# A change to a kernel

A Trainium2 kernel in raw Bass. Each change is traced through the code before it is run; then its result is given, and at the end why.

## The inputs

From the reference program:

~~~python
kernel_name = 'mk_gnn_ffn_d4_gnn_r32_4947c1'
~~~

The reference program's inputs, by name, type and shape:

~~~text
x: float32 [3125, 256]
src: int32 [50000]
dst: int32 [50000]
edge_weight: float32 [50000]
node_vec: float32 [3125]
L0_gnn_W: float32 [256, 256]
L0_ffn_gate_w: float32 [256, 8]
L0_ffn_gate_b: float32 [8]
L0_ffn_w1: float32 [8, 256, 1024]
L0_ffn_b1: float32 [8, 1024]
L0_ffn_w2: float32 [8, 1024, 256]
L0_ffn_b2: float32 [8, 256]
L1_gnn_W: float32 [3, 256, 256]
L1_gnn_b: float32 [3, 256]
L1_ffn_Wr: float32 [256, 8]
L1_ffn_W1s: float32 [256, 1024]
L1_ffn_b1s: float32 [1024]
L1_ffn_W2s: float32 [1024, 256]
L1_ffn_b2s: float32 [256]
L1_ffn_W1p: float32 [8, 256, 1024]
L1_ffn_b1p: float32 [8, 1024]
L1_ffn_W2p: float32 [8, 1024, 256]
L1_ffn_b2p: float32 [8, 256]
L2_gnn_W: float32 [256, 256]
L2_gnn_b: float32 [256]
L2_gnn_gamma: float32 [256]
L2_gnn_beta: float32 [256]
L2_ffn_router_w1: float32 [256, 128]
L2_ffn_router_b1: float32 [128]
L2_ffn_router_w2: float32 [128, 6]
L2_ffn_router_b2: float32 [6]
L2_ffn_expert_w1: float32 [6, 256, 256]
L2_ffn_expert_b1: float32 [6, 256]
L2_ffn_expert_w2: float32 [6, 256, 256]
L2_ffn_expert_b2: float32 [6, 256]
L2_ffn_expert_w3: float32 [6, 256, 256]
L2_ffn_expert_b3: float32 [6, 256]
L3_gnn_gat_w: float32 [256, 256]
L3_gnn_gat_a_src: float32 [4, 64]
L3_gnn_gat_a_tgt: float32 [4, 64]
L3_gnn_gat_b: float32 [256]
L3_gnn_ln_local_g: float32 [256]
L3_gnn_ln_local_b: float32 [256]
L3_gnn_ln_global_g: float32 [256]
L3_gnn_ln_global_b: float32 [256]
L3_gnn_ln2_g: float32 [256]
L3_gnn_ln2_b: float32 [256]
L3_gnn_in_proj_w: float32 [512, 256]
L3_gnn_conv_w: float32 [256, 4]
L3_gnn_conv_b: float32 [256]
L3_gnn_x_proj_w: float32 [48, 256]
L3_gnn_dt_proj_w: float32 [256, 16]
L3_gnn_dt_proj_b: float32 [256]
L3_gnn_A_log: float32 [256, 16]
L3_gnn_D_param: float32 [256]
L3_gnn_out_proj_w: float32 [256, 256]
L3_gnn_wl: float32 [256, 256]
L3_gnn_wg: float32 [256, 256]
L3_gnn_ff1_w: float32 [512, 256]
L3_gnn_ff1_b: float32 [512]
L3_gnn_ff2_w: float32 [256, 512]
L3_gnn_ff2_b: float32 [256]
L3_ffn_W1: float32 [256, 1024]
L3_ffn_b1: float32 [1024]
L3_ffn_Wg: float32 [1024, 8]
L3_ffn_bg: float32 [8]
L3_ffn_Wd: float32 [8, 1024, 256]
L3_ffn_bd: float32 [8, 256]
~~~

## The kernel

This version passes the check below. Parts that the changes do not touch are left out, as marked.

~~~python
from contextlib import ExitStack
import concourse.bass as bass
from concourse import mybir
ALU = mybir.AluOpType
ACT = mybir.ActivationFunctionType
F32 = mybir.dt.float32
BF16 = mybir.dt.bfloat16
I32 = mybir.dt.int32
U32 = mybir.dt.uint32
AX_X = mybir.AxisListType.X
RMAX = bass.bass_isa.ReduceOp.max
P = 128
N_NODES = 3125
D = 256
KD = D // P
NT = (N_NODES + P - 1) // P
NP = NT * P
LAST = N_NODES - (NT - 1) * P
G = 5
NG = NT // G
N_EDGES = 50000
EP, EC = 125, 400
SLOT_TILES = (N_EDGES + NT * (P - 1)) // P
RING = 16
HALF = RING // 2
ST = (SLOT_TILES + RING - 1) // RING * RING
SP_ = ST + RING
# ... lines 28 to 30 left out
MAX_BLOCKS = 48
HEADS, STATES, TAPS, RANK = 4, 16, 4, 16
CH = 400
NCH = NP // CH
TC = 640
NTC = NP // TC
STEP = RING // 2
STEPS = ST // STEP
ROW = D + HEADS
DEAD = NP - 1
PARTS = 3
ds, ts = bass.ds, bass.ts
# ... lines 43 to 45 left out
    def __init__(self, nc, name):
        self.nc, self.name, self.ctx, self.nums = nc, name, ExitStack(), []
        self.free = {kind: iter(numbers) for kind, numbers in SEMAPHORES.items()}
    def __enter__(self):
        return self
    def sem(self, name, kind="engine"):
        s = self.ctx.enter_context(self.nc.semaphore(f"{self.name}_{name}", next(self.free[kind])))
        self.nums.append(s.num)
        return s
    def sems(self, name, n, kind="engine"):
        return [self.sem(f"{name}{i}", kind) for i in range(n)]
    def row_dmas(self, n, each):
        return [RowDma(self.nc, j, each) for j in range(n)]
    def sb(self, name, shape, dt=F32):
        return self.ctx.enter_context(self.nc.sbuf_tensor(f"{self.name}_{name}", shape, dt))
    def ps(self, name, shape, dt=F32):
        return self.ctx.enter_context(self.nc.psum_tensor(f"{self.name}_{name}", shape, dt))
# ... lines 63 to 68 left out
class RowDma:
    values = {}
    def __init__(self, nc, j, each):
        self.sem = nc.row_dma[j]
        self.start = self.values.get(j, 0)
        self.values[j] = self.start + each
    def wait(self, eng, count):
        eng.wait_ge(self.sem, self.start + count)
class Chain:
    def __init__(self, eng, sem):
        self.eng, self.sem, self.n = eng, sem, 0
    def __call__(self, ins):
        self.n += 1
        ins.then_inc(self.sem, 1)
        self.eng.wait_ge(self.sem, self.n)
def load_constants(nc, k, x):
    with Phase(nc, "init") as ph:
        ld, dv, gp = ph.sems("ld", 2, "hardware"), ph.sem("dv"), ph.sem("gp")
# ... lines 87 to 90 left out
            def _(sp):
                sp.dma_start(k.x[:, 0:NT - 1, :], x[0:(NT - 1) * P, :].rearrange("(t p) d -> p t d", p=P)).then_inc(ld[0], 16)
                sp.wait_ge(dv, 1)
                sp.dma_start(k.x[0:LAST, NT - 1, :], x[(NT - 1) * P:N_NODES, :]).then_inc(ld[1], 16)
                sp.wait_ge(ld[0], 16)
                sp.wait_ge(ld[1], 16)
# ... lines 97 to 125 left out
GROUP = 5
def sort_edges(nc, k, src, dst, weight, by_src, by_dst, rec, xbuf, noise, vrow_dram, table, eps=1e-5):
    with Phase(nc, "es") as ph:
        ld, filled, back = ph.sems("ld", 3, "hardware"), ph.sem("filled", "hardware"), ph.sem("back", "hardware")
        cleared, stored = ph.sem("cleared", "hardware"), ph.sems("stored", G, "hardware")
        nld, vst, vld = ph.sem("nld", "hardware"), ph.sem("vst", "hardware"), ph.sem("vld", "hardware")
        placed, passed = [RowDma(nc, RING + h, 8 * EC) for h in range(2)], ph.sem("passed")
# ... lines 133 to 135 left out
        valued, vturned, rooted, root, rowed, measured, moved_on = (ph.sem(n) for n in ("valued", "vturned", "rooted", "root", "rowed", "stats", "onward"))
# ... lines 137 to 152 left out
        earlier, tied = ph.sb("earlier", [P, P]), ph.sb("tied", [P, P])
        below, upto, ties = (ph.sb(n, [P, NT]) for n in ("below", "upto", "ties"))
        st, stage = ph.sb("st", [P, NT, 6]), ph.sb("stage", [P, G, D])
        mean, var, dif, rstd = (ph.sb(n, [P, NT]) for n in ("mean", "var", "dif", "rstd"))
        pt, pown, ppos = ph.ps("pt", [P, 2, 512]), ph.ps("pown", [P, 512]), ph.ps("ppos", [P, 512])
        pdeg, pval, pturn = ph.ps("pdeg", [P, 2, 512]), ph.ps("pval", [P, 512]), ph.ps("pturn", [P, 512])
        vrow, less = k.t[:, 0, :], k.t[:, 1, :]
        groups = EC // GROUP
# ... lines 161 to 189 left out
            def _(g):
                g.wait_ge(filled, 16)
                g.wait_ge(slots, 1)
                for c in range(EC):
                    if c % HALF == 0 and c >= RING:
                        placed[c // HALF % 2].wait(g, 16 * HALF * (c // RING))
                        g.sem_inc(passed, 1)
                    g.indirect_dma_start(rec, bass.IndirectOffsetOnAxis(ap=tgt[:, c:c + 1], axis=0), recs[:, c, :], None).then_inc(placed[c // HALF % 2].sem, 16)
# ... lines 198 to 389 left out
def normalise(nc, name, k, scale=None, table=None, keep=False, dest=None, eps=1e-5, spill=None):
    with Phase(nc, name) as ph:
        dve, root, ready = ph.sem("dve"), ph.sem("root"), ph.sem("ready")
        tdone, evac, stored = ph.sems("tdone", G), ph.sems("evac", G), ph.sems("stored", G, "hardware")
        st = ph.sb("st", [P, NT, 6])
        mean, var, dif, rstd = (ph.sb(n, [P, NT]) for n in ("mean", "var", "dif", "rstd"))
        stage = ph.sb("stage", [P, G, D])
        pt = ph.ps("pt", [P, G, 512])
        spilled = ph.sem("spilled", "hardware")
# ... lines 399 to 432 left out
            def _(a):
                a.wait_ge(dve, NT + 7)
                a.activation(rstd[:, :], var[:, :], ACT.Sqrt).then_inc(root, 1)
                if dest is not None:
                    with a.Fori(0, NG) as i:
                        for j in range(G):
                            a.wait_ge(tdone[j], i + 1)
                            a.copy(dest[:, :, ds((i * G + j) * P, P)], pt[:, j, 0:D].rearrange("p (k n) -> p k n", k=KD)).then_inc(evac[j], 1)
# ... lines 441 to 452 left out
                def _(sp):
                    sp.dma_start(spill, k.x).then_inc(spilled, 16)
                    sp.wait_ge(spilled, 16)
            if table is not None:
                @b.sync
                def _(sp):
                    with sp.Fori(0, NG) as i:
                        for j in range(G):
                            sp.wait_ge(ready, i * G + j + 1)
                            sp.dma_start(table[ds((i * G + j) * P, P), 0:D], stage[:, j, :]).then_inc(stored[j], 16)
                    for s in stored:
                        sp.wait_ge(s, 16 * NG)
# ... lines 465 to 467 left out
def aggregate(nc, name, k, lists, table, acc, clear):
    gi, kl, wl, own = lists
    iters = ST // RING
    with Phase(nc, name) as ph:
        staged, landed, passed = ph.sem("staged"), ph.row_dmas(RING, 16 * iters), ph.sem("passed")
        oh_ready, summed, added = ph.sem("oh"), ph.sem("summed"), ph.sem("added")
        ix = ph.sb("ix", [P, RING], U32)
        rows, oh = ph.sb("rows", [P, RING, D]), ph.sb("oh", [P, RING, P])
        NB = 4
# ... lines 477 to 479 left out
            def _(g):
                with g.Fori(0, iters) as i:
                    for j in range(RING):
                        if j % HALF == 0:
                            g.wait_ge(staged, 2 * i + j // HALF + 1)
                            g.sem_inc(passed, 1)
                        g.indirect_dma_start(rows[:, j, :], None, table,
                                             bass.IndirectOffsetOnAxis(ap=ix[:, j:j + 1], axis=0)).then_inc(landed[j].sem, 16)
# ... lines 488 to 528 left out
def transform(nc, name, k, acc, w, mode, bias=None, table=None):
    with Phase(nc, name) as ph:
        ld, inn, mul, fin, passed = ph.sems("ld", 2, "hardware"), ph.sems("inn", G), ph.sems("mul", G), ph.sem("fin"), ph.sem("passed")
        free, ready = ph.sems("free", G), ph.sem("ready")
        tdone, evac, stored = ph.sems("tdone", G), ph.sem("evac"), ph.sems("stored", G, "hardware")
        wsb = ph.sb("w", [P, KD, D])
        ast = ph.sb("ast", [P, G, KD, P])
        tmp, out = ph.sb("tmp", [P, G, D]), ph.sb("out", [P, G, D])
        bb = ph.sb("bb", [P, D])
        pz = ph.ps("pz", [P, G, 512])
# ... lines 539 to 618 left out
BLOCK = 2 * P
# ... lines 620 to 624 left out
def logits(nc, name, k, hidden, w, bias, E, lg, act=None, w_in=None, b_in=None):
    C = NP // NG
    H = C // 2
    FT = hidden // P
    MB = min(4, 2 * FT)
    with Phase(nc, name) as ph:
        ld = ph.sem("ld", "hardware")
        mid, mid_act = ph.sem("mid"), ph.sem("mid_act")
        passed = ph.sem("passed")
        mul, evac, tr, put = ph.sem("mul"), ph.sem("evac"), ph.sem("tr"), ph.sem("put")
        wsb, bsb = ph.sb("w", [P, FT, E]), ph.sb("b", [E, 1])
        lst = ph.sb("lst", [E, C])
        pl, pt = ph.ps("pl", [P, 2, 512]), ph.ps("pt", [P, 512])
# ... lines 638 to 644 left out
            def _(sp):
                sp.dma_start(wsb[:, :, :], w.rearrange("(f p) e -> p f e", p=P)).then_inc(ld, 16)
                if bias is not None:
                    sp.dma_start(bsb[:, :], bias.rearrange("(e a) -> e a", a=1)).then_inc(ld, 16)
                if w_in is not None:
                    sp.dma_start(win[:, :, :], w_in.rearrange("(k p) f -> p k f", p=P)).then_inc(ld, 16)
                    sp.dma_start(bin_[:, :], b_in).then_inc(ld, 16)
# ... lines 652 to 693 left out
            def _(v):
                with v.Fori(0, NG) as i:
                    v.wait_ge(tr, i + 1)
                    v.tensor_copy(lg[:, ds(i * G, G), :], pt[:, 0:G * E].rearrange("p (t e) -> p t e", e=E)).then_inc(put, 1)
# ... lines 698 to 711 left out
class SharedExpert:
    HALF = G * P // 2
# ... lines 714 to 719 left out
        self.ph, self.py = ph.ps("sh_ph", [P, 2, 512]), ph.ps("sh_py", [P, 2, 512])
        self.ld, self.raised, self.bent, self.given, self.added, self.biased = (
            ph.sem("sh_ld", "hardware"), ph.sem("sh_raised"), ph.sem("sh_bent"), ph.sem("sh_given"), ph.sem("sh_added"), ph.sem("sh_biased"))
    def load(self, sp):
        w1, b1, w2, b2 = self.weights
        sp.dma_start(self.w1[:, :, :], w1.rearrange("(k p) f -> p k f", p=P)).then_inc(self.ld, 16)
        sp.dma_start(self.b1[:, :], b1).then_inc(self.ld, 16)
        sp.dma_start(self.w2[:, :, :], w2.rearrange("(f p) n -> p f n", p=P)).then_inc(self.ld, 16)
        sp.dma_start(self.b2[:, :], b2.partition_broadcast(P)).then_inc(self.ld, 16)
    def begin(self, pe):
        pe.wait_ge(self.ld, 64)
# ... lines 731 to 768 left out
def route(nc, name, k, lg, E, kind, xbuf, nblocks, share=None, size=BLOCK):
    C = {"capacity": 1, "top1": 1, "shared": 2, "soft2": 2}[kind]
    EE = E
# ... lines 772 to 779 left out
        before, tot, incl = (ph.sb(n, [P, N, EE]) for n in ("before", "tot", "incl"))
        nb_i, nb, endb, startb = ph.sb("nb_i", [P, EE], I32), ph.sb("nb", [P, EE]), ph.sb("endb", [P, EE]), ph.sb("startb", [P, EE])
# ... lines 782 to 894 left out
                def _(sp):
                    sh.load(sp)
            @b.gpsimd
            def _(g):
                g.wait_ge(ready, 1)
                for t in range(NT):
                    for q in range(C):
                        g.indirect_dma_start(xbuf, bass.IndirectOffsetOnAxis(ap=tgt_u[:, q * NT + t:q * NT + t + 1], axis=0),
                                             k.y[:, t, :], None).then_inc(placed.sem, 16)
                placed.wait(g, 16 * N)
def expert_blocks(nc, name, k, xbuf, ybuf, nblocks, hidden, last, size=BLOCK):
# ... lines 906 to 908 left out
    NB, NR = 4, size // P
# ... lines 910 to 915 left out
    with Phase(nc, name) as ph:
        loaded, once, xloaded = ph.sems("loaded", 2, "hardware"), ph.sem("once", "hardware"), ph.sems("xloaded", 2, "hardware")
        xt_done, xt_copied = ph.sems("xt_done", 2), ph.sems("xt_copied", 2)
        hmul, hact, ymul, ydone = ph.sem("hmul"), ph.sem("hact"), ph.sem("ymul"), ph.sem("ydone")
        stored, passed = ph.row_dmas(2, 16 * (nblocks // 2)), ph.sem("passed")
        xb, xt = ph.sb("xb", [P, 2, NR, D]), ph.sb("xt", [P, 2, KD, size])
        ws, bs = [], []
        for q, (w, _, _) in enumerate(hidden):
# ... lines 924 to 928 left out
        ys = ph.sb("ys", [P, 2, NR, D])
        pt, phid, py = ph.ps("pt", [P, 2, 512]), ph.ps("phid", [P, NB, 512]), ph.ps("py", [P, 2, 512])
        iters = nblocks // 2
        with nc.Block() as b:
# ... lines 933 to 993 left out
            def _(a):
# ... lines 995 to 1000 left out
                def block(i, s, more):
                    B = i * 2 + s
                    a.wait_ge(loaded[s], 16 * n_ld * i + 16 * n_ld)
                    for l, (kt, ft) in enumerate(dims):
                        sl = s if hidden[l][0].shape[0] > 1 else 0
                        for f in range(ft):
                            a.wait_ge(hmul, B * NF + offs[l] + f + 1)
                            a.activation(hs[l][:, f, :], phid[:, (offs[l] + f) % NB, 0:size], hidden[l][2],
                                         bias=bs[l][:, sl, f:f + 1]).then_inc(hact, 1)
# ... lines 1010 to 1018 left out
            def _(v):
                v.sem_inc(ydone, 2)
                with v.Fori(0, iters) as i:
                    for s in range(2):
                        stored[s].wait(v, 16 * i)
                        v.wait_ge(loaded[s], 16 * n_ld * i + 16 * n_ld)
                        for n in range(NR):
                            v.wait_ge(ymul, (i * 2 + s) * NR + n + 1)
                            v.tensor_tensor(ys[:, s, n, :], py[:, (s * NR + n) % 2, 0:D], bls[:, s, :], ALU.add).then_inc(ydone, 1)
            @b.gpsimd
            def _(g):
                with g.Fori(0, iters) as i:
                    for s in range(2):
                        B = i * 2 + s
                        g.wait_ge(ydone, B * NR + NR + 2)
                        g.sem_inc(passed, 1)
                        g.dma_start(ybuf[ds(B * size, size), :].rearrange("(n p) d -> p n d", p=P), ys[:, s, :, :]).then_inc(stored[s].sem, 16)
                for s in stored:
                    s.wait(g, 16 * iters)
def combine(nc, name, k, ybuf, C):
    with Phase(nc, name) as ph:
        staged, landed, added, passed = ph.sem("staged"), ph.row_dmas(G, 16 * C * NG), ph.sem("added"), ph.sem("passed")
        ix, rows = ph.sb("ix", [P, G], U32), ph.sb("rows", [P, G, D])
        with nc.Block() as b:
            @b.gpsimd
            def _(g):
                with g.Fori(0, C * NG) as i:
                    for j in range(G):
                        g.wait_ge(staged, i * G + j + 1)
                        g.sem_inc(passed, 1)
                        g.indirect_dma_start(rows[:, j, :], None, ybuf, bass.IndirectOffsetOnAxis(ap=ix[:, j:j + 1], axis=0)).then_inc(landed[j].sem, 16)
            @b.vector
            def _(v):
                for j in range(G):
                    v.tensor_copy(ix[:, j:j + 1], k.back[:, j:j + 1]).then_inc(staged, 1)
                for q in range(C):
                    with v.Fori(0, NG) as i:
                        for j in range(G):
                            xt = k.x[:, ds(i * G + j, 1), :].rearrange("p a d -> p (a d)")
                            n = q * NT + i * G + j
                            landed[j].wait(v, 16 * i + 16 * q * NG + 16)
                            v.wait_ge(added, n)
                            v.scalar_tensor_tensor(xt, rows[:, j, :], k.coef[:, ds(i * G + j + q * NT, 1)], xt, ALU.mult, ALU.add).then_inc(added, 1)
                            v.wait_ge(added, n + 1)
                            v.tensor_copy(ix[:, j:j + 1], k.back[:, ds(i * G + j + q * NT + G, 1)]).then_inc(staged, 1)
def degrees(nc, k):
    with Phase(nc, "deg") as ph:
        d, r = ph.sem("d"), ph.sem("r")
        with nc.Block() as b:
            @b.vector
            def _(v):
                v.tensor_scalar(k.dinv[:, :], k.deg_in[:, :], 1.0, None, ALU.add).then_inc(d, 1)
                v.wait_ge(r, 1)
                v.reciprocal(k.dinv[:, :], k.dinv[:, :]).then_inc(d, 1)
            @b.scalar
# ... lines 1074 to 1079 stand in the diff
        gm, bt, mean, var = (ph.sb(n, [P, D]) for n in ("gm", "bt", "mean", "var"))
        sq = ph.sb("sq", [P, G, D])
        tmp, zero, cleared = ph.sb("tmp", [P, G, D]), ph.sb("zero", [P, D]), ph.sem("cleared")
        pm = ph.ps("pm", [P, 2, 512])
        with nc.Block() as b:
            @b.sync
            def _(sp):
                sp.dma_start(gm[:, :], gamma.partition_broadcast(P)).then_inc(ld, 16)
                sp.dma_start(bt[:, :], beta.partition_broadcast(P)).then_inc(ld, 16)
            @b.tensor
            def _(pe):
                pe.matmul(pm[:, 0, 0:D], k.ones[:, :], k.y[:, 0, :], start=True, stop=False)
                with pe.Fori(0, NG - 1) as i:
# ... lines 1093 to 1109 left out
            def _(v):
                c = Chain(v, dve)
                v.memset(zero[:, :], 0.0).then_inc(cleared, 1)
                v.wait_ge(summed, 1)
                c(v.tensor_scalar(mean[:, :], pm[:, 0, 0:D], 1.0 / N_NODES, None, ALU.mult))
                with v.Fori(0, NG) as i:
                    for j in range(G):
                        yt = k.y[:, ds(i * G + j, 1), :].rearrange("p a d -> p (a d)")
                        v.tensor_tensor(yt, yt, mean[:, :], ALU.subtract).then_inc(centred, 1)
                v.wait_ge(summed, 1 + NT)
                c(v.tensor_scalar(var[:, :], pm[:, 1, 0:D], 1.0 / N_NODES, eps, ALU.mult, ALU.add))
                v.wait_ge(root, 1)
# ... lines 1122 to 1125 left out
                with v.Fori(0, NG) as i:
                    at = n + i * G * 3
                    v.wait_ge(dve, at)
                    for j in range(G):
                        v.tensor_tensor(tmp[:, j, :], k.y[:, ds(i * G + j, 1), :].rearrange("p a d -> p (a d)"), var[:, :], ALU.mult).then_inc(dve, 1)
# ... lines 1131 to 1146 left out
def affine_norm(nc, name, k, src, gain, bias, dest, add, eps=1e-5, refill=None):
    with Phase(nc, name) as ph:
        ld, dve, root = ph.sem("ld", "hardware"), ph.sem("dve"), ph.sem("root")
        filled = ph.sem("filled", "hardware")
        st = ph.sb("st", [P, NT, 6])
        mean, var, dif, rstd = (ph.sb(n, [P, NT]) for n in ("mean", "var", "dif", "rstd"))
        gb, bb, tmp = ph.sb("gb", [P, D]), ph.sb("bb", [P, D]), ph.sb("tmp", [P, G, D])
        with nc.Block() as b:
            @b.sync
            def _(sp):
                sp.dma_start(gb[:, :], gain.partition_broadcast(P)).then_inc(ld, 16)
                sp.dma_start(bb[:, :], bias.partition_broadcast(P)).then_inc(ld, 16)
                if refill is not None:
                    sp.dma_start(k.x, refill).then_inc(filled, 16)
                    sp.wait_ge(filled, 16)
            @b.vector
            def _(v):
# ... lines 1164 to 1180 left out
                with v.Fori(0, NG) as i:
                    rows = [dest[:, ds(i * G + j, 1), :].rearrange("p a d -> p (a d)") for j in range(G)]
# ... lines 1183 to 1198 left out
            def _(a):
                a.wait_ge(dve, NT + 7)
                a.activation(rstd[:, :], var[:, :], ACT.Sqrt).then_inc(root, 1)
def turn(nc, name, k, dest, rows=None, table=None):
    with Phase(nc, name) as ph:
        staged, tdone, evac = ph.sem("staged"), ph.sems("tdone", G), ph.sems("evac", G)
        landed = ph.sems("landed", G, "hardware")
        stage = ph.sb("stage", [P, G, D])
        pt = ph.ps("pt", [P, G, 512])
# ... lines 1208 to 1210 left out
                def _(sp):
                    with sp.Fori(0, NG) as i:
                        for j in range(G):
                            sp.wait_ge(tdone[j], i)
                            sp.dma_start(stage[:, j, :], table[ds((i * G + j) * P, P), :]).then_inc(landed[j], 16)
            else:
                @b.vector
                def _(v):
                    with v.Fori(0, NG) as i:
                        for j in range(G):
                            v.wait_ge(tdone[j], i)
                            v.tensor_copy(stage[:, j, :], rows[:, ds(i * G + j, 1), :].rearrange("p a d -> p (a d)")).then_inc(staged, 1)
# ... lines 1223 to 1235 left out
            def _(a):
                with a.Fori(0, NG) as i:
                    for j in range(G):
                        a.wait_ge(tdone[j], i + 1)
                        a.copy(dest[:, :, ds((i * G + j) * P, P)], pt[:, j, 0:D].rearrange("p (k n) -> p k n", k=KD)).then_inc(evac[j], 1)
def turn_back(nc, name, k, src, rows):
    with Phase(nc, name) as ph:
        staged, tdone, evac = ph.sem("staged"), ph.sems("tdone", G), ph.sems("evac", G)
        stage = ph.sb("stage", [P, G, KD, P])
        pt = ph.ps("pt", [P, G, 512])
        with nc.Block() as b:
            @b.scalar
            def _(a):
                with a.Fori(0, NG) as i:
                    for j in range(G):
                        a.wait_ge(tdone[j], i)
                        a.copy(stage[:, j, :, :], src[:, :, ds((i * G + j) * P, P)]).then_inc(staged, 1)
# ... lines 1253 to 1262 left out
            def _(v):
                with v.Fori(0, NG) as i:
                    for j in range(G):
                        v.wait_ge(tdone[j], i + 1)
                        v.tensor_copy(rows[:, ds(i * G + j, 1), :].rearrange("p a d -> p (a d)"), pt[:, j, 0:D]).then_inc(evac[j], 1)
def gate_rows(nc, k, zs, kept):
    with Phase(nc, "gz") as ph:
        landed, used, asked = ph.sems("landed", 2, "hardware"), ph.sem("used"), ph.sem("asked")
# ... lines 1271 to 1274 left out
            def _(a):
                with a.Fori(0, NCH // 2) as i:
                    for s in range(2):
                        a.wait_ge(landed[s], 16 * i + 16)
                        a.activation(z[:, s, :, :], z[:, s, :, :], ACT.Silu).then_inc(silu, 1)
# ... lines 1280 to 1290 left out
            def _(v):
                v.sem_inc(used, 2)
                with v.Fori(0, NCH // 2) as i:
                    for s in range(2):
                        v.wait_ge(silu, 2 * i + s + 1)
                        t = k.t[:, :, ds((2 * i + s) * CH, CH)]
                        v.tensor_tensor(t, t, z[:, s, :, :], ALU.mult).then_inc(used, 1)
def fetch_rows(nc, k, table):
    with Phase(nc, "fr") as ph:
        landed = ph.row_dmas(G, 16 * NG)
        staged, passed, added = ph.sem("staged"), ph.sem("passed"), ph.sem("added")
        ix, rows = ph.sb("ix", [P, G], U32), ph.sb("rows", [P, G, D])
        with nc.Block() as b:
            @b.gpsimd
            def _(g):
                with g.Fori(0, NG) as i:
                    for j in range(G):
                        g.wait_ge(staged, i * G + j + 1)
                        g.sem_inc(passed, 1)
                        g.indirect_dma_start(rows[:, j, :], None, table, bass.IndirectOffsetOnAxis(ap=ix[:, j:j + 1], axis=0)).then_inc(landed[j].sem, 16)
# ... lines 1311 to 1322 left out
        ld, dve, act = ph.sem("ld", "hardware"), ph.sem("dve"), ph.sem("act")
        bb, inv, low = ph.sb("bb", [P, D]), ph.sb("inv", [P, NT, HEADS]), ph.sb("low", [P, NT, D])
# ... lines 1325 to 1330 left out
            def _(sp):
                sp.dma_start(bb[:, :], bias.partition_broadcast(P)).then_inc(ld, 16)
# ... lines 1333 to 1362 left out
            def _(pe):
                pe.wait_ge(risen, 1)
                pe.matmul(pb[:, 0:NT], k.ones[0:1, :], gap[:, :], start=True, stop=True).then_inc(told, 1)
            @b.scalar
            def _(a):
                a.wait_ge(begun, 7)
                a.activation(gap[:, :], gap[:, :], ACT.Exp).then_inc(powered, 1)
                a.wait_ge(dve, 5 + HEADS)
                a.activation(low[:, :, :], low[:, :, :], ACT.Exp).then_inc(act, 1)
def gate_and_feed(nc, k, t2, wl, wg, w1, b1, w2, b2):
    KH = 2 * KD
    with Phase(nc, "gf") as ph:
        ld = ph.sem("ld", "hardware")
# ... lines 1376 to 1379 left out
        gate, dif, hid = ph.sb("gate", [P, KD, CH]), ph.sb("dif", [P, KD, CH]), ph.sb("hid", [P, KH, CH])
# ... lines 1381 to 1383 left out
            def _(sp):
                for dst, w in ((wls, wl), (wgs, wg), (w1s, w1), (w2s, w2)):
                    sp.dma_start(dst[:, :, :], w.rearrange("(k p) n -> p k n", p=P)).then_inc(ld, 16)
                sp.dma_start(b1s[:, :], b1).then_inc(ld, 16)
                sp.dma_start(b2s[:, :], b2).then_inc(ld, 16)
# ... lines 1389 to 1467 left out
        self.k, self.table, self.kl_rows, self.ag = k, table, kl_rows, ag
        self.gi, self.kl, _, self.own = lists
        self.landed = ph.row_dmas(2, 16 * STEP * (STEPS // 2))
# ... lines 1471 to 1473 left out
        self.weighed, self.summed, self.added, self.chain, self.passed, self.asked, self.went = (ph.sem("at_" + n) for n in ("weighed", "summed", "added", "chain", "passed", "asked", "went"))
        self.ix = ph.sb("at_ix", [P, 2, STEP], U32)
        self.rows, self.oh = ph.sb("at_rows", [P, RING, ROW]), ph.sb("at_oh", [P, RING, P])
# ... lines 1477 to 1533 left out
    def add(self, v, d, h, tiles, which=range(STEP)):
# ... lines 1535 to 1567 left out
        tiles = load_tiles(pe, self.pe_registers, self.own, s * STEP)
# ... lines 1569 to 1608 left out
def project_heads(nc, k, w, heads, lists, table, xs, kl_rows):
    W = D + 2 * HEADS
    kl = lists[1]
    with Phase(nc, "tg") as ph:
        ld, mul, ready, done, passed = ph.sem("ld", "hardware"), ph.sem("mul"), ph.sem("ready"), ph.sem("done"), ph.sem("passed")
        stored, spilled, dve, turned, cast = ph.sems("stored", G, "hardware"), ph.sem("spilled", "hardware"), ph.sem("dve"), ph.sem("turned"), ph.sem("cast")
        placed = ph.row_dmas(1, 16 * NT)[0]
        wsb, head, prod = ph.sb("w", [P, KD, W]), ph.sb("head", [P, 2, D]), ph.sb("prod", [P, KD, 2, D])
        out, dead, klt = ph.sb("out", [P, G, ROW]), ph.sb("dead", [P, 1]), ph.sb("klt", [P, 4, P], BF16)
        pz, pk = ph.ps("pz", [P, G, 512]), ph.ps("pk", [P, 4, P])
# ... lines 1619 to 1635 left out
            def _(g):
                for t in range(NT):
                    g.indirect_dma_start(xs, bass.IndirectOffsetOnAxis(ap=k.rank[:, t:t + 1], axis=0), k.y[:, t, :], None).then_inc(placed.sem, 16)
                placed.wait(g, 16 * NT)
# ... lines 1640 to 1680 left out
def mamba_and_attention(nc, k, w, lists, kl_rows, drams):
    xs, zs, bc, table, y_kept = drams
# ... lines 1683 to 1687 left out
    with Phase(nc, "mx") as ph:
# ... lines 1689 to 1691 left out
        stage = work[:, 0:G * D].rearrange("p (j d) -> p j d", j=G)
# ... lines 1693 to 1715 left out
        with nc.Block() as b:
# ... lines 1717 to 1771 left out
            def _(g):
                ga.gather(g)
# ... lines 1774 to 1857 left out
            def _(a):
# ... lines 1859 to 1912 left out
                def keep(pair, state, s):
# ... lines 1914 to 1930 left out
            def _(v):
# ... lines 1932 to 1989 left out
                def multiply(pair, c, s):
                    for o in range(KD):
                        v.wait_ge(b_landed[s], 16 * pair + 16)
                        v.wait_ge(summed, (pair * 2 + s) * KD + o + 1)
                        v.tensor_tensor(dbx[:, s, o, :], xc[:, o, ds(c * TC, TC)], bb[:, s, :], ALU.mult).then_inc(multiplied, 1)
                def scan(pair, state, s):
                    for o in range(KD):
# ... lines 1997 to 2000 left out
                        v.tensor_tensor_scan(da[:, s, o, :], da[:, s, o, :], dbx[:, s, o, :], last[:, o, ds(state, 1)], ALU.mult, ALU.add).then_inc(scanned, 1)
# ... lines 2002 to 2006 left out
                with v.Fori(0, NTC) as t:
                    with v.Fori(0, STATES // 4) as n:
                        for p in range(2):
# ... lines 2010 to 2013 left out
                            multiply(pair, t, 0)
                            scan(pair, n * 4 + p * 2, 0)
                            outputs(pair, 0)
                            tiles = ga.tiles(v, *before)
                            ga.add(v, *before, tiles, FIRST)
                            multiply(pair, t, 1)
                            scan(pair, n * 4 + p * 2 + 1, 1)
                            ga.add(v, *before, tiles, REST)
                            ga.scores(v, d + N0, p)
                            outputs(pair, 1)
                            ga.rise(v, d + N0, p)
                            ga.pick(v, d + N0, p)
                    v.wait_ge(closed, 2 * KD * t + 2 * KD)
                    for o in range(KD):
                        y = k.t[:, o, ds(t * TC, TC)].rearrange("p (a n) -> p a n", a=2)
# ... lines 2029 to 2035 stand in the diff
    with ExitStack() as ctx:
# ... lines 2037 to 2043 stand in the diff
        transform(nc, "tm", k, k.t, w("out_proj_w"), "rows", table=ys)
        k.x, k.y = k.y, k.x
        k.rows = sb("rows", [P, NT, D])
        local_rows(nc, k, by_dst, w("gat_b"))
        affine_norm(nc, "nl", k, k.rows, w("ln_local_g"), w("ln_local_b"), k.rows, False, refill=x_kept)
        turn(nc, "tl", k, k.t, rows=k.rows)
        fetch_rows(nc, k, ys)
        affine_norm(nc, "ng", k, k.rows, w("ln_global_g"), w("ln_global_b"), k.rows, False)
        with nc.sbuf_tensor("t2", [P, KD, NP], F32) as t2:
            turn(nc, "tt", k, t2, rows=k.rows)
            gate_and_feed(nc, k, t2, w("wl"), w("wg"), w("ff1_w"), w("ff1_b"), w("ff2_w"), w("ff2_b"))
        turn_back(nc, "tb", k, k.t, k.y)
        affine_norm(nc, "n2g", k, k.y, w("ln2_g"), w("ln2_b"), k.x, True)
class Keep:
    pass
def program(nc, a, out):
    k = Keep()
    with ExitStack() as ctx:
        def sb(name, shape, dt=F32):
            return ctx.enter_context(nc.sbuf_tensor(name, shape, dt))
# ... lines 2064 to 2070 left out
        k.ident, k.before, k.ones, k.onesmask = (sb(n, [P, P]) for n in ("ident", "before", "ones", "onesmask"))
        k.iota, k.onerow = sb("iota", [P, SP_]), sb("onerow", [P, EC])
        k.pnum, k.pnum_i, k.lastmask = sb("pnum", [P, 1]), sb("pnum_i", [P, 1], I32), sb("lastmask", [P, 1])
        k.dinv, k.deg_in, k.deg_out = sb("dinv", [P, NT]), sb("deg_in", [P, NT]), sb("deg_out", [P, NT])
        by_src = (sb("s_gi", [P, SP_], U32), sb("s_kl", [P, SP_]), sb("s_wl", [P, SP_]), sb("s_own", [1, SP_], I32))
        by_dst = (sb("d_gi", [P, SP_], U32), sb("d_kl", [P, SP_]), None, sb("d_own", [1, SP_], I32))
        k.lg, k.expert, k.small = sb("lg", [P, NT, 8]), sb("expert", [P, NT, 9]), sb("small", [P, NT])
        k.coef, k.back = sb("coef", [P, 3 * NT]), sb("back", [P, 3 * NT + G], U32)
        k.block_expert = sb("block_expert", [1, MAX_BLOCKS], I32)
        xbuf, ybuf = dram("xbuf", (MAX_BLOCKS * BLOCK + 3 * NP, D)), dram("ybuf", (MAX_BLOCKS * BLOCK, D))
        RowDma.values.clear()
        nc.row_dma = [ctx.enter_context(nc.semaphore(f"row_dma{j}", n)) for j, n in enumerate(ROW_DMAS)]
        table = dram("table", (NP, D))
        rec = dram("rec", (P * ST, REC), I32)
        xs, ys, heads = dram("xs", (NP, D)), dram("ys", (NP, D)), dram("heads", (NP, ROW))
        x_kept, y_kept, kl_rows = dram("x_kept", (P, NT, D)), dram("y_kept", (P, NT, D)), dram("kl_rows", (SP_ * P,), BF16)
        zs, bc, vrow = dram("zs", (P, KD, NP)), dram("bc", (2 * STATES, NP)), dram("vrow", (NP,))
        def edges(v):
            return v.rearrange("(p c) -> p c", c=EC)
# ... lines 2090 to 2113 stand in the diff
        normalise(nc, "n5", k, keep=True, dest=k.t)
        logits(nc, "g5", k, P, a["L2_ffn_router_w2"], a["L2_ffn_router_b2"], 6, k.lg[:, :, 0:6], ACT.Relu, a["L2_ffn_router_w1"], a["L2_ffn_router_b1"])
        nb = block_count(2 * N_NODES, 6)
# ... lines 2117 to 2124 stand in the diff
        route(nc, "r7", k, k.lg[:, :, 0:8], 8, "top1", xbuf, nb, size=P)
        expert_blocks(nc, "e7", k, xbuf, ybuf, nb, [(a["L3_ffn_W1"].unsqueeze(0), a["L3_ffn_b1"].unsqueeze(0), ACT.Gelu)], (a["L3_ffn_Wd"], a["L3_ffn_bd"]), size=P)
        combine(nc, "c7", k, ybuf[0:nb * P, :], 1)
        store(nc, k, out)
def store(nc, k, out):
    with Phase(nc, "out") as ph:
        done = ph.sems("done", 2, "hardware")
        with nc.Block() as b:
            @b.sync
            def _(sp):
                sp.dma_start(out[0:(NT - 1) * P, :].rearrange("(t p) d -> p t d", p=P), k.x[:, 0:NT - 1, :]).then_inc(done[0], 16)
                sp.dma_start(out[(NT - 1) * P:N_NODES, :], k.x[0:LAST, NT - 1, :]).then_inc(done[1], 16)
                sp.wait_ge(done[0], 16)
                sp.wait_ge(done[1], 16)
# ... lines 2139 to 2176 left out
~~~

## The check

Each version is built for the chip and then run in the instruction-level simulator with its race detector on. The run must end, and the outputs must be finite and agree with the reference within bounds. A version can fail by a data race, a semaphore race, a deadlock, NaN or inf, wrong values, a read of memory that it has not written, or a refusal by the build. The simulator fills memory that was never written with NaN and refuses most reads of bytes that still belong to an earlier tile.

## Change 1, to the kernel above

~~~diff
--- before.py
+++ after.py
@@ -1074,6 +1074,202 @@
             def _(a):
                 a.wait_ge(d, 1)
                 a.activation(k.dinv[:, :], k.dinv[:, :], ACT.Sqrt).then_inc(r, 1)
+class Transformed:
+    BUFS = 3
+    def __init__(self, acc, w, bias=None):
+        self.acc, self.w, self.bias = acc, w, bias
+    def begin(self, nc, k, ph):
+        self.k = k
+        self.ld, self.mul, self.added = ph.sem("ld", "hardware"), ph.sem("mul"), ph.sem("added")
+        self.freed = ph.sem("freed") if self.bias is not None else self.added
+        self.wsb, self.bb, self.tmp = ph.sb("w", [P, KD, D]), ph.sb("bb", [P, D]), ph.sb("tmp", [P, G, D])
+        self.pz = ph.ps("pz", [P, self.BUFS, 512])
+        self.loads = 16 * (1 + (self.bias is not None))
+    def load(self, sp):
+        sp.dma_start(self.wsb[:, :, :], self.w.rearrange("(k p) n -> p k n", p=P)).then_inc(self.ld, 16)
+        if self.bias is not None:
+            sp.dma_start(self.bb[:, :], self.bias.partition_broadcast(P)).then_inc(self.ld, 16)
+    def multiply(self, pe, t):
+        if t == 0:
+            pe.wait_ge(self.ld, self.loads)
+        if t >= self.BUFS:
+            pe.wait_ge(self.freed, t - self.BUFS + 1)
+        for q in range(KD):
+            mm = pe.matmul(self.pz[:, t % self.BUFS, 0:D], self.acc[:, q, ts(t, P)], self.wsb[:, q, :], start=q == 0, stop=q == KD - 1)
+        mm.then_inc(self.mul, 1)
+    def update(self, v, tiles):
+        x, k = self.k.x, self.k
+        if self.bias is None:
+            for t in tiles:
+                v.wait_ge(self.mul, t + 1)
+                v.tensor_tensor(x[:, t, :], x[:, t, :], self.pz[:, t % self.BUFS, 0:D], ALU.add).then_inc(self.added, 1)
+            return
+        if tiles[0] == 0:
+            v.wait_ge(self.ld, self.loads)
+        else:
+            v.wait_ge(self.added, tiles[0])
+        for t in tiles:
+            v.wait_ge(self.mul, t + 1)
+            v.scalar_tensor_tensor(self.tmp[:, t % G, :], self.pz[:, t % self.BUFS, 0:D], k.dinv[:, t:t + 1], self.bb[:, :],
+                                   ALU.mult, ALU.add).then_inc(self.freed, 1)
+        for t in tiles:
+            v.wait_ge(self.freed, t + 1)
+            v.scalar_tensor_tensor(x[:, t, :], self.tmp[:, t % G, :], 0.0, x[:, t, :], ALU.max, ALU.add).then_inc(self.added, 1)
+class Gathered:
+    RING = 16
+    def __init__(self, ybuf, choices):
+        self.ybuf, self.choices = ybuf, choices
+    def begin(self, nc, k, ph):
+        self.k = k
+        self.landed = [RowDma(nc, n, 16 * self.choices * len(range(n, NT, self.RING))) for n in range(self.RING)]
+        self.once, self.added, self.passed = ph.sem("once"), ph.sem("added"), ph.sem("passed")
+        self.rows = ph.sb("rows", [P, self.RING, self.choices, D])
+    def fetch(self, g):
+        back = self.k.back
+        for t in range(NT):
+            if t >= self.RING:
+                g.wait_ge(self.added, t - self.RING + 1)
+                g.sem_inc(self.passed, 1)
+            for q in range(self.choices):
+                g.indirect_dma_start(self.rows[:, t % self.RING, q, :], None, self.ybuf,
+                                     bass.IndirectOffsetOnAxis(ap=back[:, q * NT + t:q * NT + t + 1], axis=0)).then_inc(self.landed[t % self.RING].sem, 16)
+    def update(self, v, tiles):
+        x, coef = self.k.x, self.k.coef
+        for q in range(self.choices):
+            last = q == self.choices - 1
+            for t in tiles:
+                if q == 0:
+                    self.landed[t % self.RING].wait(v, 16 * self.choices * (t // self.RING + 1))
+                else:
+                    v.wait_ge(self.once, t + 1)
+                v.scalar_tensor_tensor(x[:, t, :], self.rows[:, t % self.RING, q, :], coef[:, q * NT + t:q * NT + t + 1], x[:, t, :],
+                                       ALU.mult, ALU.add).then_inc(self.added if last else self.once, 1)
+def refresh(nc, name, k, source, scale=None, table=None, keep=False, dest=None, gate=None, spill=None, eps=1e-5):
+    TB, SLOTS = 3, 2 * G
+    with Phase(nc, name) as ph:
+        source.begin(nc, k, ph)
+        dve, measured, varied, root, scaled = ph.sem("dve"), ph.sem("measured"), ph.sem("varied"), ph.sem("root"), ph.sem("scaled")
+        tdone, evac, judged = ph.sem("tdone"), ph.sem("evac"), ph.sem("judged")
+        st = ph.sb("st", [P, NT, 6])
+        mean, var, dif, rstd = (ph.sb(n, [P, NT]) for n in ("mean", "var", "dif", "rstd"))
+        if not keep:
+            stage = ph.sb("stage", [P, SLOTS, D])
+        if table is not None:
+            stored = ph.sems("stored", SLOTS, "hardware")
+        if spill is not None:
+            spilled = ph.sem("spilled", "hardware")
+        if dest is not None:
+            pt = ph.ps("pt", [P, TB, 512])
+        if gate is not None:
+            gw, gb, E, lg = gate
+            gld = ph.sem("gld", "hardware")
+            gws, gbs = ph.sb("gw", [P, KD, E]), ph.sb("gb", [P, E])
+            pl = ph.ps("pl", [P, 512])
+        groups = [range(g * G, (g + 1) * G) for g in range(NG)]
+        def scaled_row(t):
+            return k.y[:, t, :] if keep else stage[:, t % SLOTS, :]
+        with nc.Block() as b:
+            if isinstance(source, Transformed) or gate is not None or table is not None or spill is not None:
+                @b.sync
+                def _(sp):
+                    if isinstance(source, Transformed):
+                        source.load(sp)
+                    if gate is not None:
+                        sp.dma_start(gws[:, :, :], gw.rearrange("(k p) e -> p k e", p=P)).then_inc(gld, 16)
+                        if gb is not None:
+                            sp.dma_start(gbs[:, :], gb.partition_broadcast(P)).then_inc(gld, 16)
+                    if table is not None:
+                        for t in range(NT):
+                            sp.wait_ge(scaled, t + 1)
+                            sp.dma_start(table[ts(t, P), 0:D], scaled_row(t)).then_inc(stored[t % SLOTS], 16)
+                    if spill is not None:
+                        sp.wait_ge(source.added, NT)
+                        sp.dma_start(spill, k.x).then_inc(spilled, 16)
+                        sp.wait_ge(spilled, 16)
+                    if table is not None:
+                        for n, s in enumerate(stored):
+                            sp.wait_ge(s, 16 * len(range(n, NT, SLOTS)))
+            if isinstance(source, Gathered):
+                @b.gpsimd
+                def _(g):
+                    source.fetch(g)
+            @b.vector
+            def _(v):
+                c = Chain(v, dve)
+                def scale_rows(g):
+                    tiles = groups[g]
+                    s = slice(tiles[0], tiles[-1] + 1)
+                    v.wait_ge(root, g + 1)
+                    c(v.reciprocal(rstd[:, s], rstd[:, s]))
+                    if scale is not None:
+                        c(v.tensor_tensor(rstd[:, s], rstd[:, s], scale[:, s], ALU.mult))
+                    for t in tiles:
+                        if not keep and t >= SLOTS:
+                            if dest is not None:
+                                v.wait_ge(tdone, t - SLOTS + 1)
+                            if table is not None:
+                                v.wait_ge(stored[t % SLOTS], 16 * (t // SLOTS))
+                        v.tensor_scalar(scaled_row(t), k.x[:, t, :], mean[:, t:t + 1], rstd[:, t:t + 1], ALU.subtract, ALU.mult).then_inc(scaled, 1)
+                for g, tiles in enumerate(groups):
+                    s = slice(tiles[0], tiles[-1] + 1)
+                    source.update(v, tiles)
+                    for t in tiles:
+                        v.wait_ge(source.added, t + 1)
+                        v.bn_stats(st[:, t, :], k.x[:, t, :]).then_inc(measured, 1)
+                    v.wait_ge(measured, tiles[-1] + 1)
+                    c(v.tensor_tensor(mean[:, s], st[:, s, 1], st[:, s, 4], ALU.add))
+                    c(v.tensor_scalar(mean[:, s], mean[:, s], 0.5, None, ALU.mult))
+                    c(v.tensor_tensor(dif[:, s], st[:, s, 1], st[:, s, 4], ALU.subtract))
+                    c(v.tensor_tensor(dif[:, s], dif[:, s], dif[:, s], ALU.mult))
+                    c(v.tensor_scalar(dif[:, s], dif[:, s], 0.25, eps, ALU.mult, ALU.add))
+                    c(v.tensor_tensor(var[:, s], st[:, s, 2], st[:, s, 5], ALU.add))
+                    c(v.scalar_tensor_tensor(var[:, s], var[:, s], 1.0 / D, dif[:, s], ALU.mult, ALU.add))
+                    v.sem_inc(varied, 1)
+                    if g:
+                        scale_rows(g - 1)
+                scale_rows(NG - 1)
+                if gate is not None:
+                    v.wait_ge(judged, NT)
+                    logits_ = pl[:, 0:NT * E].rearrange("p (t e) -> p t e", e=E)
+                    if gb is not None:
+                        v.wait_ge(gld, 32)
+                        v.tensor_tensor(lg, logits_, gbs[:, :].unsqueeze(1).broadcast_to([P, NT, E]), ALU.add)
+                    else:
+                        v.tensor_copy(lg, logits_)
+            @b.scalar
+            def _(a):
+                for g in range(NG + 1):
+                    if g < NG:
+                        s = slice(groups[g][0], groups[g][-1] + 1)
+                        a.wait_ge(varied, g + 1)
+                        a.activation(rstd[:, s], var[:, s], ACT.Sqrt).then_inc(root, 1)
+                    if g and dest is not None:
+                        for t in groups[g - 1]:
+                            a.wait_ge(tdone, t + 1)
+                            a.copy(dest[:, :, ts(t, P)], pt[:, t % TB, 0:D].rearrange("p (k n) -> p k n", k=KD)).then_inc(evac, 1)
+            if dest is not None:
+                @b.tensor
+                def _(pe):
+                    for g in range(NG + 2):
+                        if g < NG and isinstance(source, Transformed):
+                            for t in groups[g]:
+                                source.multiply(pe, t)
+                        if 0 < g <= NG:
+                            for t in groups[g - 1]:
+                                pe.wait_ge(scaled, t + 1)
+                                if t >= TB:
+                                    pe.wait_ge(evac, t - TB + 1)
+                                for q in range(KD):
+                                    mm = pe.transpose(pt[:, t % TB, q * P:(q + 1) * P], scaled_row(t)[:, q * P:(q + 1) * P], k.ident[:, :])
+                                mm.then_inc(tdone, 1)
+                        if g > 1 and gate is not None:
+                            if g == 2:
+                                pe.wait_ge(gld, 32 if gb is not None else 16)
+                            for t in groups[g - 2]:
+                                pe.wait_ge(evac, t + 1)
+                                for q in range(KD):
+                                    mm = pe.matmul(pl[:, t * E:(t + 1) * E], dest[:, q, ts(t, P)], gws[:, q, :], start=q == 0, stop=q == KD - 1)
+                                mm.then_inc(judged, 1)
 def batch_norm(nc, k, gamma, beta, eps=1e-5):
     with Phase(nc, "bn") as ph:
         ld, dve, summed, centred, squared, root = ph.sem("ld", "hardware"), ph.sem("dve"), ph.sem("summed"), ph.sem("centred"), ph.sem("squared"), ph.sem("root")
@@ -2029,7 +2225,7 @@
                         v.tensor_tensor(y, y, pmm[:, 2 * o:2 * o + 2, 0:H2], ALU.add).then_inc(flushed, 1)
                 end = (STEPS // 2 - 1, 1)
                 ga.add(v, *end, ga.tiles(v, *end))
-def attention_layer(nc, k, a, by_dst, drams):
+def attention_layer(nc, k, a, by_dst, source, drams):
     xs, ys, zs, bc, table, kl_rows, x_kept, y_kept = drams
     def w(name):
         return a["L3_gnn_" + name]
@@ -2037,7 +2233,7 @@
         def sb(name, shape, dt=F32):
             return ctx.enter_context(nc.sbuf_tensor(name, shape, dt))
         k.score, k.hist = sb("score", [P, NT, HEADS]), sb("hist", [P, STEPS + 1])
-        normalise(nc, "n6", k, keep=True, dest=k.t, spill=x_kept)
+        refresh(nc, "c5", k, source, keep=True, dest=k.t, spill=x_kept)
         project_heads(nc, k, w("gat_w"), (w("gat_a_src"), w("gat_a_tgt")), by_dst, table, xs, kl_rows)
         mamba_and_attention(nc, k, w, by_dst, kl_rows, (xs, zs, bc, table, y_kept))
         gate_rows(nc, k, zs, y_kept)
@@ -2090,24 +2286,20 @@
         load_constants(nc, k, a["x"])
         sort_edges(nc, k, edges(a["src"]), edges(a["dst"]), edges(a["edge_weight"]), by_src, by_dst, rec, xbuf[0:MAX_BLOCKS * BLOCK, :], a["node_vec"], vrow, table)
         aggregate(nc, "a0", k, by_src, table, k.t, True)
-        transform(nc, "t0", k, k.t, a["L0_gnn_WT"], "add")
-        normalise(nc, "n1", k, keep=True, dest=k.t)
-        logits(nc, "g1", k, D, a["L0_ffn_gate_w"], a["L0_ffn_gate_b"], 8, k.lg[:, :, 0:8])
+        refresh(nc, "t0", k, Transformed(k.t, a["L0_gnn_WT"]), keep=True, dest=k.t, gate=(a["L0_ffn_gate_w"], a["L0_ffn_gate_b"], 8, k.lg[:, :, 0:8]))
         route(nc, "r1", k, k.lg[:, :, 0:8], 8, "capacity", xbuf, 16)
         expert_blocks(nc, "e1", k, xbuf, ybuf, 16, [(a["L0_ffn_w1"], a["L0_ffn_b1"], ACT.Relu)], (a["L0_ffn_w2"], a["L0_ffn_b2"]))
-        combine(nc, "c1", k, ybuf[0:16 * BLOCK, :], 1)
         degrees(nc, k)
-        normalise(nc, "n2", k, scale=k.dinv, table=table, dest=k.t)
+        refresh(nc, "c1", k, Gathered(ybuf[0:16 * BLOCK, :], 1), scale=k.dinv, table=table, dest=k.t)
         for l in range(3):
             aggregate(nc, f"a2{l}", k, by_dst, table, k.t, False)
-            transform(nc, f"t2{l}", k, k.t, a["L1_gnn_W"][l], "next" if l < 2 else "last", a["L1_gnn_b"][l], table)
-        normalise(nc, "n3", k, keep=True, dest=k.t)
-        logits(nc, "g3", k, D, a["L1_ffn_Wr"], None, 8, k.lg[:, :, 0:8])
+            if l < 2:
+                transform(nc, f"t2{l}", k, k.t, a["L1_gnn_W"][l], "next", a["L1_gnn_b"][l], table)
+        refresh(nc, "t22", k, Transformed(k.t, a["L1_gnn_W"][2], a["L1_gnn_b"][2]), keep=True, dest=k.t, gate=(a["L1_ffn_Wr"], None, 8, k.lg[:, :, 0:8]))
         nb = block_count(2 * N_NODES, 8)
         route(nc, "r3", k, k.lg[:, :, 0:8], 8, "shared", xbuf, nb, share=[a["L1_ffn_" + n][8] for n in ("W1", "b1", "W2", "b2")])
         expert_blocks(nc, "e3", k, xbuf, ybuf, nb, [(a["L1_ffn_W1"], a["L1_ffn_b1"], ACT.Gelu)], (a["L1_ffn_W2"], a["L1_ffn_b2"]))
-        combine(nc, "c3", k, ybuf[0:nb * BLOCK, :], 2)
-        normalise(nc, "n4", k, scale=k.dinv, table=table, dest=k.t)
+        refresh(nc, "c3", k, Gathered(ybuf[0:nb * BLOCK, :], 2), scale=k.dinv, table=table, dest=k.t)
         aggregate(nc, "a4", k, by_dst, table, k.t, False)
         transform(nc, "t4", k, k.t, a["L2_gnn_WT"], "keep", a["L2_gnn_b"])
         batch_norm(nc, k, a["L2_gnn_gamma"], a["L2_gnn_beta"])
@@ -2117,8 +2309,8 @@
         route(nc, "r5", k, k.lg[:, :, 0:6], 6, "soft2", xbuf, nb)
         expert_blocks(nc, "e5", k, xbuf, ybuf, nb, [(a["L2_ffn_expert_w1"], a["L2_ffn_expert_b1"], ACT.Relu), (a["L2_ffn_expert_w2"], a["L2_ffn_expert_b2"], ACT.Relu)],
                       (a["L2_ffn_expert_w3"], a["L2_ffn_expert_b3"]))
-        combine(nc, "c5", k, ybuf[0:nb * BLOCK, :], 2)
-        attention_layer(nc, k, a, by_dst, (xs, ys, zs, bc, heads, kl_rows, x_kept, y_kept))
+        last = Gathered(ybuf[0:nb * BLOCK, :], 2)
+        attention_layer(nc, k, a, by_dst, last, (xs, ys, zs, bc, heads, kl_rows, x_kept, y_kept))
         normalise(nc, "n7", k, keep=True, dest=k.t)
         logits(nc, "g7", k, 1024, a["L3_ffn_Wg"], a["L3_ffn_bg"], 8, k.lg[:, :, 0:8], ACT.Gelu, a["L3_ffn_W1"], a["L3_ffn_b1"])
         nb = block_count(N_NODES, 8, P)
~~~

### Trace

1. The diff, hunk by hunk.
 - `Transformed`: new; semaphores `ld`, `mul`, `added`, `freed`; SBUF `w`, `bb`, `tmp`; PSUM `pz`, 3 banks.
 - `Gathered`: new; 16 row semaphores, `once`, `added`, `passed`; SBUF `rows` [P,16,choices,D].
 - `refresh`: new; fuses the source's x update, layer norm, transpose into `dest`, DRAM `table`, `spill`, and router logits in `pl`; PSUM `pt` 3 banks, `pl` 1.
 - `attention_layer`: takes `source`; `normalise` n6 becomes `refresh` c5 with `spill`.
 - `program`: t0/n1/g1, c1/n2, t22/n3/g3, c3/n4 and c5/n6 merge; `degrees` now precedes c1.

2. `Transformed.multiply`. NT = 25, BUFS = 3. t=0..2 use banks 0..2 after `ld` reaches 16 (no bias) or 32. t=3 waits `freed >= 1`, t=24 waits `freed >= 22`, the read of tile 21 in bank 0. Can PE, issuing ten multiplies before any transpose, starve? Vector's `update` takes tiles one by one on `mul`, so `freed` advances inside the group in both branches. With a bias, all five first-loop operations raise `freed` before the second loop needs anything. PE proceeds.

3. `tmp[:, t % G, :]`: group 1 overwrites slots 0..4. The guard `v.wait_ge(self.added, tiles[0])`, 5 there, follows the last reads of group 0. The second loop waits `freed >= t+1` before reading `tmp`. `bb` is covered by the `ld` wait of 32, the full count of both DMAs. Each `scalar_tensor_tensor` has one PSUM tensor, which the Trainium skill's PSUM page permits. The slot is safe.

4. `Transformed(k.t, ...)` with `dest=k.t`: the accumulator is also the destination. Does a copy into tile t destroy an unread operand? The copy waits `tdone >= t+1`; that transpose waits `scaled >= t+1`; scaling follows the x update, which waited `mul >= t+1`. The increment sits on the second matmul, and MATMULs complete in program order. Both matmuls of tile t have read it, and other tiles use other columns. No conflict.

5. `Gathered.fetch`. t=0..15 fill slots freely; t=16 waits `added >= 1`, t=24 waits `added >= 9`. Tile 8 owned slot 8, and 9 is its final update. For two choices, `added` rises only on q=1, whose issue waited `once >= t+1`, so both halves are read before reuse. Vector's first trip waits only for t=0..4, already issued, so no cycle forms.

6. The row counts: `landed[n]` reserves 16*choices*2 for n<9 and 16*choices for n>=9, matching the DMAs issued. With two choices, tile 3 waits 32 above `start`, the complete count of both its gathers. Could tile 19's increments help meet it? Its gathers are issued only after `added >= 4`, which follows that wait. Two DMAs share one semaphore in flight, which the Trainium skill's DMA page warns of for partial counts; here the wait takes their whole sum. Indices stop at 15, while `sort_edges` already uses RING+1. The count is closed.

7. The offsets now come straight from `k.back[:, q*NT+t]`, U32 columns 0..49 of 80. The old `combine` copied the same columns into `ix`. Coefficients use the same index. Writers lie in the earlier route phase, whose body is left out, but name and columns are unchanged.

8. Statistics in `refresh`. `bn_stats` waits `source.added >= t+1`; the chain waits `measured >= tiles[-1]+1`. Every chain operation waits `dve` before the next, so `v.sem_inc(varied, 1)` comes after `var` is complete. Scalar writes only slice `s` of `rstd`, and vector waits `root >= g+1` before touching it. The mean and `rstd` slices are settled before row scaling.

9. Cross-engine cycle. Vector g=1: `update(1)`, statistics, `varied`=2, then `scale_rows(0)`. Scalar g=1 waits `varied >= 2`, raises `root` to 2, then copies group 0. PE g=1 multiplies group 1, then transposes group 0; t=3 waits `evac >= 1`. A middle trip, g=3: PE multiplies 15..19, transposes 10..14, judges 5..9 with `evac` up to 10, which scalar gives in its trip 2. Last: scalar g=4 raises `root` to 5 before its copies, vector finishes `scale_rows(4)`, PE g=5 transposes 20..24, scalar g=5 copies them, PE g=6 judges groups[4]. It runs out.

10. `stage` with 10 slots (c1, c3). t=10 waits `tdone >= 1` and `stored[0] >= 16`; t=20 waits `tdone >= 11` and `stored[0] >= 32`. Sync stores only after `scaled >= t+1`, one DMA in flight per semaphore, and drains 48 or 32 at the end. Slot reuse is closed on both readers.

11. PSUM: `pz` 3 + `pt` 3 + `pl` 1 = 7 banks of 8. `pl` holds 25*8 = 200 fp32 in one bank. Does `start` for tile t+1 erase tile t? The PSUM page says only bits clear, not data, and each tile's two matmuls finish before the next tile's `start`. Vector reads `pl` only after `judged >= 25`, when PE no longer writes. Scalar's copy and PE's next transpose use different `pt` banks, held apart by `evac`. No bank meets two engines.

12. Gate operands: lhsT `dest[:, q, ts(t,P)]` is [128,128], rhs `gws[:, q, :]` is [128,8], out [128,8]; `evac >= t+1` precedes the read. PE waits `gld` 32, or 16 without a bias. The final vector write of `lg` carries no increment. Does the next phase see it? Old phases end with increments nobody awaits too (`evac` in `normalise`), leaving the ordering to the Block's end, whose code is not printed.

13. `spill`: sync waits `added >= 25`, and x is not written afterwards in c5. `scale=k.dinv` in c1 is written by `degrees`, now placed before it. The swap of `k.x` and `k.y` comes after c5, so `self.k.x` names the right tensor.

14. Values. The update forms x + accW and x + max(0, accW*dinv + b). The replaced "add" and "last" bodies are left out, so equality cannot be read directly; the use of `dinv` and bias is coherent. Space: c3 adds about 32 KiB `rows` and 10 KiB `stage` over three 25 KiB buffers and small constants, far below 208 KiB. Hardware semaphores peak at 10 `stored` in c3, fewer than `sort_edges` takes.

15. Weighing: no fault was reached. The riskiest new access is the copy into `k.t` while it is still the multiply's operand, closed by `a.wait_ge(tdone, t + 1)`. What remains is the unprinted transform modes, the Block's end, and acceptance of `broadcast_to`. The forecast is a pass.

Verdict before the run: it passes the check (chance of passing: 83 in 100).

### Result

The version passed the check. It also gave the right result on a Trainium2 chip.

## Why change 1 passed

A near version failed with a data race:

~~~text
PsumBankConflict: PSUM bank conflict (core 0): PE WRITE(t0_pz) and the earlier DVE READ(t0_pz) both use PSUM bank 0, partitions 0-31, and nothing orders them: the earlier instruction is DVE instruction #2237 and engine PE is only synchronized with DVE instructions through #2236.
Prior Instruction I-3308 : DVE TensorTensor wait:S[t0_mul]>=1 out=[dt.float32@x_sb_set:[[6406, 128], [1, 256]]] in=[dt.float32@x_sb_set:[[6406, 128], [1, 256]], dt.float32@t0_pz_set:[[1536, 128], [1, 256]]] op=AluOpType.add  update:S[t0_added]++1
[cut]
~~~

From that version to this one:

~~~diff
--- before.py
+++ after.py
@@ -1081,5 +1081,6 @@
     def begin(self, nc, k, ph):
         self.k = k
-        self.ld, self.mul, self.freed, self.added = ph.sem("ld", "hardware"), ph.sem("mul"), ph.sem("freed"), ph.sem("added")
+        self.ld, self.mul, self.added = ph.sem("ld", "hardware"), ph.sem("mul"), ph.sem("added")
+        self.freed = ph.sem("freed") if self.bias is not None else self.added
         self.wsb, self.bb, self.tmp = ph.sb("w", [P, KD, D]), ph.sb("bb", [P, D]), ph.sb("tmp", [P, G, D])
         self.pz = ph.ps("pz", [P, self.BUFS, 512])
@@ -1103,5 +1104,4 @@
                 v.wait_ge(self.mul, t + 1)
                 v.tensor_tensor(x[:, t, :], x[:, t, :], self.pz[:, t % self.BUFS, 0:D], ALU.add).then_inc(self.added, 1)
-                v.sem_inc(self.freed, 1)
             return
         if tiles[0] == 0:
~~~

The easiest place to break is the reuse of the three `pz` banks. In the branch without a bias, tile 3's matmuls overwrite bank 0 after `pe.wait_ge(self.freed, t - self.BUFS + 1)`, which is `freed >= 1`. That wait protects tile 0's product only if the increment fires when the vector add has finished reading the bank. Here it does. `self.freed = ph.sem("freed") if self.bias is not None else self.added` makes `freed` the semaphore that the reading `tensor_tensor` itself raises with `.then_inc(self.added, 1)`.

The near version had a separate `freed`, raised by `v.sem_inc(self.freed, 1)` after the add. The Trainium skill's PSUM page gives the rule: a sequencer instruction waits only for dispatch of earlier engine instructions, whereas an update attached to an engine instruction fires on completion. The message fits. The DVE read #2237 waits `S[t0_mul]>=1` and updates only `t0_added`, and PE is synchronized only through #2236. The prior instruction is therefore tile 0's add, and the PE write to bank 0 is likely tile 3's first matmul.

The bias branch attaches `freed` to its own PSUM reader, so that line was already sound.

The trace in hindsight. The forecast was right. One sentence is false in detail: step 3 says that each `scalar_tensor_tensor` has one PSUM tensor, but the second one reads only `tmp` and `x`, both in SBUF. The rule allows at most one PSUM input, so the conclusion stands.

Step 2 decided it with "`freed >= 22`, the read of tile 21 in bank 0", which recounts correctly. It quoted neither the alias to `added` nor the attached increment, and those are what make the wait cover the read. Its stated reason was mainly that PE does not starve, and step 15 ranked the `k.t` copy as riskier.

Step 12 leaned on the unprinted end of the Block and on `evac` waits in `normalise` that are left out. Step 14 could not compare values with the unprinted transform modes. The pass settles these doubts for the checked run, along with `broadcast_to`; the chip run also gave the right result.

To carry over. When a matmul loop reuses PSUM banks behind a semaphore, check that the counted increment covers the read: attached to the engine instruction that reads the bank, it does; on a separate `sem_inc` issued after it, with no wait or drain between, it does not.
